# Second attention layer: causal masking moved from the tensor engine to a Pool pass over the exponentials, with the value refills and score/sum order rearranged

A Trainium2 kernel in raw Bass, reviewed for correctness before it was run.

## The reference

~~~python
import numpy as np
import jax
import jax.numpy as jnp
def _softmax(x, axis=-1):
    return jax.nn.softmax(x, axis=axis)
def _gelu(x):
    return jax.nn.gelu(x, approximate=True)
def _silu(x):
    return jax.nn.silu(x)
def _sigmoid(x):
    return jax.nn.sigmoid(x)
def _layernorm(x, axis=-1, eps=1e-05):
    m = jnp.mean(x, axis=axis, keepdims=True)
    v = jnp.var(x, axis=axis, keepdims=True)
    return (x - m) / jnp.sqrt(v + eps)
def _scatter_add(tgt, idx, src, axis=0):
    return tgt.at[idx].add(src)
def _segment_sum(src, seg, n):
    return jax.ops.segment_sum(src, seg, n)
kernel_name = 'mk_seq_postln_d2_jaxref_r8_158de6'
def setup_inputs(seed: int=0):
    np.random.seed(seed)
    _w = jnp.asarray
    def _L0_attn_setup():
        import jax, jax.numpy as jnp
        import numpy as np
        N_HEAD = 16
        POWER = 4
        key = jax.random.key(seed)
        k0, k1, k2 = jax.random.split(key, 3)
        B, T, C = (2, 256, 128)
        x = jax.random.normal(k0, (B, T, C), dtype=jnp.float32)
        W_attn = jax.random.normal(k1, (C, 3 * C), dtype=jnp.float32) * 0.02
        b_attn = jnp.zeros((3 * C,), dtype=jnp.float32)
        W_proj = jax.random.normal(k2, (C, C), dtype=jnp.float32) * 0.02
        b_proj = jnp.zeros((C,), dtype=jnp.float32)
        score_gain = jnp.asarray(4.0, dtype=jnp.float32)
        return {'x': x, 'W_attn': W_attn, 'b_attn': b_attn, 'W_proj': W_proj, 'b_proj': b_proj, 'score_gain': score_gain}
    _L0_attn_in = _L0_attn_setup()
    def _L0_ffn_setup():
        import jax, jax.numpy as jnp
        import numpy as np
        E = 16
        F_C = 2.0
        D = 128
        I = 4 * D
        IS = 2 * D
        B, S = (4, 128)
        key = jax.random.key(seed)
        ks = jax.random.split(key, 8)
        w = 0.02
        return {'hidden_states': jax.random.normal(ks[0], (B, S, D), dtype=jnp.float32), 'gate_w': jax.random.normal(ks[1], (E, D), dtype=jnp.float32) * w, 'Wg': jax.random.normal(ks[2], (E, I, D), dtype=jnp.float32) * w, 'Wu': jax.random.normal(ks[3], (E, I, D), dtype=jnp.float32) * w, 'Wd': jax.random.normal(ks[4], (E, D, I), dtype=jnp.float32) * w, 'Sg': jax.random.normal(ks[5], (IS, D), dtype=jnp.float32) * w, 'Su': jax.random.normal(ks[6], (IS, D), dtype=jnp.float32) * w, 'Sd': jax.random.normal(ks[7], (D, IS), dtype=jnp.float32) * w}
    _L0_ffn_in = _L0_ffn_setup()
    def _L1_attn_setup():
        import math
        import jax, jax.numpy as jnp
        import numpy as np
        D_MODEL = 128
        N_HEADS = 16
        D_K = D_MODEL // N_HEADS
        D_C = 32
        B, S = (2, 256)
        key = jax.random.key(seed)
        ks = jax.random.split(key, 7)
        sd = lambda fan_in: 1.0 / math.sqrt(fan_in)
        return {'x': jax.random.normal(ks[0], (B, S, D_MODEL), dtype=jnp.float32), 'W_dq': jax.random.uniform(ks[1], (D_MODEL, D_C), minval=-sd(D_MODEL), maxval=sd(D_MODEL), dtype=jnp.float32), 'W_uq': jax.random.uniform(ks[2], (D_C, N_HEADS * D_K), minval=-sd(D_C), maxval=sd(D_C), dtype=jnp.float32), 'W_dkv': jax.random.uniform(ks[3], (D_MODEL, D_C), minval=-sd(D_MODEL), maxval=sd(D_MODEL), dtype=jnp.float32), 'W_uk': jax.random.uniform(ks[4], (D_C, N_HEADS * D_K), minval=-sd(D_C), maxval=sd(D_C), dtype=jnp.float32), 'W_uv': jax.random.uniform(ks[5], (D_C, N_HEADS * D_K), minval=-sd(D_C), maxval=sd(D_C), dtype=jnp.float32), 'W_o': jax.random.uniform(ks[6], (N_HEADS * D_K, D_MODEL), minval=-sd(N_HEADS * D_K), maxval=sd(N_HEADS * D_K), dtype=jnp.float32)}
    _L1_attn_in = _L1_attn_setup()
    def _L1_ffn_setup():
        import jax, jax.numpy as jnp
        import numpy as np
        B, S, D, F, E, K = (4, 256, 128, 256, 8, 2)
        key = jax.random.key(seed)
        k0, k1, k2, k3, k4 = jax.random.split(key, 5)
        sD = 1.0 / np.sqrt(D).astype(np.float32)
        sF = 1.0 / np.sqrt(F).astype(np.float32)
        return {'hidden_states': jax.random.normal(k0, (B, S, D), jnp.float32), 'Wg': jax.random.normal(k1, (D, E), jnp.float32) * sD, 'W1': jax.random.normal(k2, (E, D, F), jnp.float32) * sD, 'W3': jax.random.normal(k3, (E, D, F), jnp.float32) * sD, 'W2': jax.random.normal(k4, (E, F, D), jnp.float32) * sF}
    _L1_ffn_in = _L1_ffn_setup()
    _d = {'L0_attn_x': _L0_attn_in['x'], 'L0_attn_W_attn': _L0_attn_in['W_attn'], 'L0_attn_b_attn': _L0_attn_in['b_attn'], 'L0_attn_W_proj': _L0_attn_in['W_proj'], 'L0_attn_b_proj': _L0_attn_in['b_proj'], 'L0_attn_score_gain': _L0_attn_in['score_gain'], 'L0_ffn_gate_w': _L0_ffn_in['gate_w'], 'L0_ffn_Wg': _L0_ffn_in['Wg'], 'L0_ffn_Wu': _L0_ffn_in['Wu'], 'L0_ffn_Wd': _L0_ffn_in['Wd'], 'L0_ffn_Sg': _L0_ffn_in['Sg'], 'L0_ffn_Su': _L0_ffn_in['Su'], 'L0_ffn_Sd': _L0_ffn_in['Sd'], 'L1_attn_W_dq': _L1_attn_in['W_dq'], 'L1_attn_W_uq': _L1_attn_in['W_uq'], 'L1_attn_W_dkv': _L1_attn_in['W_dkv'], 'L1_attn_W_uk': _L1_attn_in['W_uk'], 'L1_attn_W_uv': _L1_attn_in['W_uv'], 'L1_attn_W_o': _L1_attn_in['W_o'], 'L1_ffn_Wg': _L1_ffn_in['Wg'], 'L1_ffn_W1': _L1_ffn_in['W1'], 'L1_ffn_W3': _L1_ffn_in['W3'], 'L1_ffn_W2': _L1_ffn_in['W2']}
    _x0 = _d['L0_attn_x']
    _d['L0_attn_x'] = jax.random.normal(jax.random.fold_in(jax.random.key(seed), 1), (2, 1024, 128), dtype=_x0.dtype)
    del _x0
    return _d
def reference(L0_attn_x, L0_attn_W_attn, L0_attn_b_attn, L0_attn_W_proj, L0_attn_b_proj, L0_attn_score_gain, L0_ffn_gate_w, L0_ffn_Wg, L0_ffn_Wu, L0_ffn_Wd, L0_ffn_Sg, L0_ffn_Su, L0_ffn_Sd, L1_attn_W_dq, L1_attn_W_uq, L1_attn_W_dkv, L1_attn_W_uk, L1_attn_W_uv, L1_attn_W_o, L1_ffn_Wg, L1_ffn_W1, L1_ffn_W3, L1_ffn_W2):
    def _L0_attn_ref(x, W_attn, b_attn, W_proj, b_proj, score_gain):
        import jax, jax.numpy as jnp
        import numpy as np
        N_HEAD = 16
        POWER = 4
        B, T, C = x.shape
        H = N_HEAD
        D = C // H
        qkv = x @ W_attn + b_attn
        q, k, v = jnp.split(qkv, 3, axis=-1)
        to_heads = lambda t: t.reshape(B, T, H, D).transpose(0, 2, 1, 3)
        q, k, v = (to_heads(q), to_heads(k), to_heads(v))
        s = jnp.einsum('bhtd,bhsd->bhts', q, k)
        s = s - s.mean(axis=-1, keepdims=True)
        mad = jnp.abs(s).mean(axis=-1, keepdims=True) + 1e-06
        s = s / mad * score_gain
        causal = jnp.tril(jnp.ones((T, T), dtype=bool))
        s = jnp.where(causal[None, None], s, jnp.asarray(-1000.0, s.dtype))
        r = jnp.maximum(s, 0.0) ** POWER
        att = r / (r.sum(axis=-1, keepdims=True) + 1e-06)
        y = jnp.einsum('bhts,bhsd->bhtd', att, v)
        y = y.transpose(0, 2, 1, 3).reshape(B, T, C)
        return y @ W_proj + b_proj
    def _L0_ffn_ref(hidden_states, gate_w, Wg, Wu, Wd, Sg, Su, Sd):
        import jax, jax.numpy as jnp
        import numpy as np
        E = 16
        F_C = 2.0
        D = 128
        I = 4 * D
        IS = 2 * D
        B, S = (4, 128)
        b, s, d = hidden_states.shape
        T = b * s
        C = int(T * F_C / E)
        flat_x = hidden_states.reshape(T, d)
        logits = flat_x @ gate_w.T
        scores = jax.nn.softmax(logits, axis=-1).T
        topk_weight, topk_idx = jax.lax.top_k(scores, C)
        xg = flat_x[topk_idx]
        g = jnp.einsum('ecd,eid->eci', xg, Wg)
        u = jnp.einsum('ecd,eid->eci', xg, Wu)
        h = jax.nn.gelu(g, approximate=False) * u
        eo = jnp.einsum('eci,edi->ecd', h, Wd)
        eo = eo * topk_weight[..., None]
        flat_out = jnp.zeros_like(flat_x).at[topk_idx.reshape(-1)].add(eo.reshape(-1, d))
        out = flat_out.reshape(b, s, d)
        sg = hidden_states @ Sg.T
        su = hidden_states @ Su.T
        shared = jax.nn.gelu(sg, approximate=False) * su @ Sd.T
        return out + shared
    def _L1_attn_ref(x, W_dq, W_uq, W_dkv, W_uk, W_uv, W_o):
        import math
        import jax, jax.numpy as jnp
        import numpy as np
        D_MODEL = 128
        N_HEADS = 16
        D_K = D_MODEL // N_HEADS
        D_C = 32
        B, S = (2, 256)
        Bx, Sx, _ = x.shape
        c_q = x @ W_dq
        Q = (c_q @ W_uq).reshape(Bx, Sx, N_HEADS, D_K)
        c_kv = x @ W_dkv
        K = (c_kv @ W_uk).reshape(Bx, Sx, N_HEADS, D_K)
        V = (c_kv @ W_uv).reshape(Bx, Sx, N_HEADS, D_K)
        scores = jnp.einsum('bqhd,bkhd->bhqk', Q, K) / math.sqrt(D_K)
        causal = jnp.tril(jnp.ones((Sx, Sx), dtype=bool))
        scores = jnp.where(causal, scores, -jnp.inf)
        attn = jax.nn.softmax(scores, axis=-1)
        out = jnp.einsum('bhqk,bkhd->bqhd', attn, V).reshape(Bx, Sx, N_HEADS * D_K)
        return out @ W_o
    def _L1_ffn_ref(hidden_states, Wg, W1, W3, W2):
        import jax, jax.numpy as jnp
        import numpy as np
        B, S, D, F, E, K = (4, 256, 128, 256, 8, 2)
        b, s, d = hidden_states.shape
        e = Wg.shape[1]
        x = hidden_states.reshape(-1, d)
        t = x.shape[0]
        gates = jax.nn.softmax(x @ Wg, axis=-1)
        top_g, top_i = jax.lax.top_k(gates, K)
        top_g = top_g / top_g.sum(axis=-1, keepdims=True)
        w = jnp.zeros((t, e), x.dtype).at[jnp.arange(t)[:, None], top_i].add(top_g)
        gate_h = jax.nn.silu(jnp.einsum('td,edf->etf', x, W1))
        up = jnp.einsum('td,edf->etf', x, W3)
        y = jnp.einsum('etf,efd->etd', gate_h * up, W2)
        out = jnp.einsum('te,etd->td', w, y)
        return out.reshape(b, s, d)
    x = L0_attn_x
    x = _layernorm(x + _L0_attn_ref(x, L0_attn_W_attn, L0_attn_b_attn, L0_attn_W_proj, L0_attn_b_proj, L0_attn_score_gain), axis=-1)
    x = _layernorm(x + _L0_ffn_ref(x, L0_ffn_gate_w, L0_ffn_Wg, L0_ffn_Wu, L0_ffn_Wd, L0_ffn_Sg, L0_ffn_Su, L0_ffn_Sd), axis=-1)
    x = _layernorm(x + _L1_attn_ref(x, L1_attn_W_dq, L1_attn_W_uq, L1_attn_W_dkv, L1_attn_W_uk, L1_attn_W_uv, L1_attn_W_o), axis=-1)
    x = _layernorm(x + _L1_ffn_ref(x, L1_ffn_Wg, L1_ffn_W1, L1_ffn_W3, L1_ffn_W2), axis=-1)
    return x
_drawn_inputs = setup_inputs
def setup_inputs(seed=0):
    import zlib
    import numpy as np
    out = dict(_drawn_inputs(seed))
    spreads = {'L0_attn_b_attn': (0.0, 0.1), 'L0_attn_b_proj': (0.0, 0.1)}
    factors = {'L0_ffn_gate_w': 5.746,
     'L0_ffn_Wg': 7.765,
     'L0_ffn_Wu': 4.384,
     'L0_ffn_Wd': 4.185,
     'L1_attn_W_dq': 3.147,
     'L1_attn_W_uq': 3.197,
     'L1_attn_W_uk': 3.568}
    for name, (base, spread) in spreads.items():
        noise = np.random.default_rng([zlib.crc32(name.encode()), seed]).standard_normal(out[name].shape)
        drawn = base * np.exp(spread * noise) if base else spread * noise
        out[name] = jnp.asarray(drawn.astype(out[name].dtype))
    for name, factor in factors.items():
        out[name] = (out[name] * factor).astype(out[name].dtype)
    return out
~~~

## The kernel before

This version passed the check below.

Parts that the change does not touch are left out, as marked.

~~~python
from contextlib import ExitStack
import concourse.bass as bass
from concourse import mybir
F32 = mybir.dt.float32
BF16 = mybir.dt.bfloat16
F16 = mybir.dt.float16
I32 = mybir.dt.int32
U32 = mybir.dt.uint32
ALU = mybir.AluOpType
ACT = mybir.ActivationFunctionType
AX = mybir.AxisListType
P = 128
B = 2
T = 1024
NT = B * T // P
KT = T // P
H = 16
D = P // H
HQ = 4
NQ = B * H // HQ
BANK = 512
REP = 3
ROWS = REP * REP * D
VW = 32
EPS_LN = 1e-5
STEPS = [(0,)] + [(kt, KT - kt) for kt in range(1, KT // 2)] + [(KT // 2,)]
NS = len(STEPS)
POOL_HEADS = [3, 2, 3, 2, 2]
def pieces(s):
    out, at = [], 0
    for kt in STEPS[s]:
# ... lines 32 to 43 left out
def value_cuts(s):
    return [(kt, at + qa - kt * P, qa, qb) for kt, at, n in pieces(s)[0] for qa, qb in cut(kt * P, T, 0)]
def spread(main, extra):
    out, done = [], 0
    for n, item in enumerate(main):
# ... lines 49 to 53 left out
TAIL = [(i, hh) for i in range(KT - 1) for hh in range(HQ)]
TAIL_AT = [len(TAIL) * s // NS for s in range(NS + 1)]
def step_jobs(s):
    return spread([("c", hh) for hh in range(HQ)], [("u", n) for n in range(TAIL_AT[s], TAIL_AT[s + 1])])
JOBS = [(s, kind, n) for s in range(NS) for kind, n in step_jobs(s)]
NJ = len(JOBS)
STEP_AT = [[job[0] for job in JOBS].index(s) for s in range(NS)] + [NJ]
RELU_AT = {(s, n): j for j, (s, kind, n) in enumerate(JOBS) if kind == "c"}
NORM_AT = 2
TAIL_JOB = [j for j in range(NJ) if JOBS[j][1] == "u"]
TURN_AT, HELD, EVAC_AT = STEP_AT[2] + (2 - STEP_AT[2]) % 3, 6, STEP_AT[1] + 4
SLOT = [n % 3 if n < TURN_AT else (n - TURN_AT) % 2 if n < TURN_AT + HELD else (n - TURN_AT - HELD + 2) % 3
        for n in range(NJ)]
PREV = [max(m for m in range(-NJ, n) if SLOT[m % NJ] == SLOT[n]) for n in range(NJ)]
E0 = 16
I0 = 4 * P
CAP = 2 * B * T // E0
NH = CAP // P
IS = 2 * P
EB = P // E0
XW = P + E0
E1 = 8
TOP = 2
F1 = 2 * P
DC = 32
MROWS = ROWS + REP
NEG = -1e30
CH = B * T // BANK
CT = BANK // P
STACK_DMAS = REP + 1
SCORE_BITS = 30
ROUNDS = SCORE_BITS // 2
MAX_JOBS = [((0, CT * 2, 2), [(0, 0, P), (4, BANK, P)]), ((1, CT * 2, 2), [(1, 0, 2 * P), (5, BANK, 2 * P)]),
# ... lines 87 to 89 left out
MAX = [(hh, n) for hh in range(HQ) for n in range(len(MAX_JOBS))]
MAX_AT = [0, 0, 11, 23, 35, len(MAX)]
FIRST_TURN = 8
def build(nc, a, out):
    with ExitStack() as whole:
        def sem(name):
            return whole.enter_context(nc.semaphore(name))
        def dram(name, shape, dt):
            return nc.dram_tensor(name, shape, dt, kind="Internal").ap()
        def sb(name, shape, dt, scope=whole):
            return scope.enter_context(nc.sbuf_tensor(name, shape, dt))
# ... lines 101 to 105 left out
        causal_ps = [whole.enter_context(nc.psum_tensor(f"causal_ps{i}", [P, T], F32)) for i in range(2)]
        tail_ps = whole.enter_context(nc.psum_tensor("tail_ps", [P, T], F32))
        acc_ps = whole.enter_context(nc.psum_tensor("acc_ps", [P, T], F32))
# ... lines 109 to 111 left out
        X = sb("X", [P, NT, P], F32)
        XT = sb("XT", [P, NT * P], F32)
        Y = sb("Y", [P, B, KT, P], F32)
        ident = sb("ident", [P, P], F32)
        Z = sb("Z", [P, NT, P], F32)
# ... lines 117 to 121 left out
        YT = sb("YT", [P, 2, BANK], F32)
        pt = sb("pt", [P, 2, REP, T], BF16)
        VS = sb("VS", [P, 2, KT, HQ * VW], F32)
        A = ExitStack()
# ... lines 126 to 136 left out
        QS = sb("QS", [P, 2, HQ, T], BF16, A)
        KS = sb("KS", [P, 2, HQ, T], BF16, A)
# ... lines 139 to 177 left out
        M = ExitStack()
# ... lines 179 to 184 left out
        S = sb("S", [P, NT, E0], F32, M)
# ... lines 186 to 188 left out
        SC = sb("SC", [P, 2, P], F32, M)
# ... lines 190 to 224 left out
        G = sb("G", [P, 4, NH, XW], F32, M)
        w_tok = sb("w_tok", [P, 4, NH], F32, M)
        GT = sb("GT", [P, 2, CAP], F32, M)
        wg = sb("wg", [P, 4, I0], F32, M)
        wu = sb("wu", [P, 4, I0], F32, M)
        wd = sb("wd", [P, 4, I0], F32, M)
        act_e = sb("act_e", [P, 4, CAP], F32, M)
        hid_e = sb("hid_e", [P, 2, 4, CAP], F32, M)
        out_e = sb("out_e", [P, 2, NH, P], F32, M)
        M.close()
        N = ExitStack()
        w_down = sb("w_down", [P, 2 * DC], F32, N)
        w_up = sb("w_up", [2 * DC, 2, P], F32, N)
        latent = sb("latent", [2 * DC, B * T], F32, N)
        QM = sb("QM", [P, 2, HQ, T], BF16, N)
        KM = sb("KM", [P, 2, HQ, T], BF16, N)
        QE = sb("QE", [P, 2, HQ, T], BF16, N)
        KE = sb("KE", [P, 2, HQ, T], BF16, N)
        EX = sb("EX", [P, 2, HQ, T], F32, N)
        Esb = sb("Esb", [P, T], F32, N)
        projE = EX[:, :, :, :].rearrange("p a h t -> p (a h t)").rearrange("p (m t) -> p m t", t=T)
        mx = sb("mx", [P, 2, HQ, 12], F32, N)
        mxt = sb("mxt", [P, HQ, KT], F32, N)
        mparts = sb("mparts", [HQ * KT, REP, P], BF16, N)
        mrest = sb("mrest", [HQ * KT, P], F32, N)
        mask = sb("mask", [P, P], BF16, N)
        identb = sb("identb", [P, P], BF16, N)
        mask_f = sb("mask_f", [P, P], F32, N)
        den = sb("den", [P, KT * HQ], F32, N)
        N.close()
        F = ExitStack()
        gate1 = sb("gate1", [P, E1], F32, F)
        GG = sb("GG", [P, NT, E1], F32, F)
        rowF = sb("rowF", [P, 3, NT], F32, F)
        cmp_a = sb("cmp_a", [P, NT, E1, E1], F32, F)
        cmp_b = sb("cmp_b", [P, NT, E1, E1], F32, F)
        lower = sb("lower", [P, E1, E1], F32, F)
        rankF = sb("rankF", [P, NT, E1], F32, F)
        GW = sb("GW", [P, NT, E1], F32, F)
        WT = sb("WT", [P, E1, NT], F32, F)
        w1 = sb("w1", [P, 2, F1], F32, F)
        w3 = sb("w3", [P, 2, F1], F32, F)
        w2 = sb("w2", [P, 2, F1 // P, P], F32, F)
        act_f = sb("act_f", [P, 3, BANK], F32, F)
        hid_f = sb("hid_f", [P, 2, F1 // P, BANK], F32, F)
        F.close()
        ln_var = sem("ln_var")
        ln_std = sem("ln_std")
        ln_rec = sem("ln_rec")
        ln_stat = sem("ln_stat")
        ln_x = sem("ln_x")
        res_in = sem("res_in")
        yt_full = sem("yt_full")
        yt_sb = sem("yt_sb")
        out_full = sem("out_full")
        z_sb = sem("z_sb")
        xt_full = sem("xt_full")
# ... lines 282 to 308 left out
        gathered = [sem(f"gathered{k}") for k in range(4)]
        weights = [sem(f"weights{k}") for k in range(4)]
        g_turned = sem("g_turned")
        g_sb = sem("g_sb")
        up_full = sem("up_full")
        gelu_done = sem("gelu_done")
        hid_done = sem("hid_done")
        down_full = sem("down_full")
        out_sb = sem("out_sb")
        idx_ready = sem("idx_ready")
        scattered = sem("scattered")
        z_in = [sem(f"z_in{n}") for n in range(CH)]
        w2_in = sem("w2_in")
        lat_full = sem("lat_full")
        lat_sb = sem("lat_sb")
        max_in = [sem(f"max_in{i}") for i in range(2)]
        exp_in = [sem(f"exp_in{i}") for i in range(2)]
        ones_set = sem("ones_set")
        max_full = sem("max_full")
        max_done = sem("max_done")
        mx_ready = sem("mx_ready")
        mx_full = sem("mx_full")
        m_sb = sem("m_sb")
        m_chain = sem("m_chain")
        m_out = sem("m_out")
        exp_full = sem("exp_full")
        exp_done = sem("exp_done")
        exp_summed = sem("exp_summed")
        e_out = sem("e_out")
        e_turned = sem("e_turned")
        e_normed = sem("e_normed")
        e_chain = sem("e_chain")
        f_gate_in = sem("f_gate_in")
        f_logits = sem("f_logits")
        f_max = sem("f_max")
        f_exp = sem("f_exp")
        f_win = [sem(f"f_win{i}") for i in range(2)]
        f_up = sem("f_up")
        f_act = sem("f_act")
        f_hid = sem("f_hid")
        f_y = sem("f_y")
        f_acc = sem("f_acc")
        block = whole.enter_context(nc.Block())
        def at_least(eng, s, value):
            if not isinstance(value, int) or value > 0:
                eng.wait_ge(s, value)
        def maxima(par, n, scores, reduce, op, **how):
            hh, c = MAX[n]
            (o0, step, cnt), groups = MAX_JOBS[c]
            w = groups[0][2]
            return reduce(mx[:, par, hh, o0:o0 + step * (cnt - 1) + 1:step],
                          scores[:, 0:cnt * w].rearrange("p (c w) -> p c w", w=w), AX.X, op, **how)
        @block.sync
        def _(sp):
            sp.dma_start(w_attn[:, 0:2 * P], a["w_qk"]).then_inc(w_in, 16)
# ... lines 364 to 464 left out
            with sp.Fori(0, NQ // 2 - 2) as j:
                for par in range(2):
                    sp.wait_ge(max_full, len(MAX) * (2 * j + 1 + par))
                    load_max(j + 2, par)
                    store_max(2 * j + 2 + par)
                    sp.wait_ge(exp_summed, NS * (2 * j + 1 + par))
                    load_exp(j + 1, par)
            for par in range(2):
                store_max(NQ - 2 + par)
                sp.wait_ge(exp_summed, NS * (NQ - 3 + par))
                load_exp(NQ // 2 - 1, par)
            sp.wait_ge(e_normed, NQ)
# ... lines 477 to 494 left out
        def _(pe):
# ... lines 496 to 514 left out
            pe.wait_ge(consts, 2)
            def fill(g, par, j):
                s, kind, n = JOBS[j]
                at_least(pe, drained, NJ * g + PREV[j] + 1)
# ... lines 519 to 533 left out
            def sums(g, par, s, powered):
# ... lines 535 to 554 left out
                return [lambda k=k: group(k) for k in range(len(cuts))]
            def turn(g, last=False):
                pe.wait_ge(acc_out, g + 1)
                pe.wait_ge(drained, NJ * (g + 1) + (PREV[TURN_AT + HELD] + 1 if not last else 0))
                for i in range(KT):
                    mm = pe.transpose(tail_ps[:, i * P:(i + 1) * P], Ysb[:, i * P:(i + 1) * P], ident[:, :])
                mm.then_inc(turned, 1)
            def quad(g, k, par, first=False):
                pe.wait_ge(stack_in[par], 16 * STACK_DMAS * (k + 1))
                for s in range(NS):
# ... lines 565 to 702 left out
            def expert_down(j, k):
# ... lines 704 to 710 left out
                mm.then_inc(down_full, 1)
            def four_experts(j, first=False, last=False):
                for k in range(4):
                    expert_up(j, k)
# ... lines 715 to 755 left out
                    if diag:
                        mm = pe.matmul(slot[:, at + w - P:at + w], mask[:, :], identb[:, :],
                                       start=False, stop=True, skip_group_check=True)
                    at += w
                return mm
            def max_job(g, par, n):
                at_least(pe, max_done, len(MAX) * (g - 2) + n - 1)
                if n < 2:
                    at_least(pe, m_sb, g)
                    at_least(pe, e_normed, g - 2)
                row_scores(tail_ps[:, n % 2 * BANK:(n % 2 + 1) * BANK], par, n).then_inc(max_full, 1)
            def first_job(g, i):
                i += len(MAX) * g
                at_least(pe, first_max, i - 5)
                row_scores(banks[i % 6], g, i % len(MAX)).then_inc(first_full, 1)
                if i == len(MAX) + FIRST_TURN - 1:
                    turn_max(0, acc_ps)
            def turn_max(g, slot=tail_ps):
                pe.wait_ge(mx_ready, g + 1)
                pe.transpose(slot[0:HQ * KT, 0:P], mxt[:, :, :], ident[:, :]).then_inc(mx_full, 1)
            def exp_scores(g, par, s, hh):
                cuts = score_cuts(s)
                def one(n):
                    kt, c0, c1, q0 = cuts[n]
                    if n == 0:
                        at_least(pe, exp_done, HQ * NS * g + HQ * s + hh - 1)
                    mm = pe.matmul(causal_ps[hh % 2][:, c0:c1], KE[0:MROWS, par, hh, kt * P:(kt + 1) * P],
                                   QE[0:MROWS, par, hh, q0:q0 + c1 - c0], start=True, stop=q0 != kt * P,
                                   skip_group_check=True)
                    if q0 == kt * P:
                        mm = pe.matmul(causal_ps[hh % 2][:, c0:c0 + P], identb[:, :], mask[:, :],
                                       start=False, stop=True, skip_group_check=True)
                    if n == len(cuts) - 1:
                        mm.then_inc(exp_full, 1)
                return [(c1 - c0, lambda n=n: one(n)) for n, (_, c0, c1, _) in enumerate(cuts)]
            def exp_sums(g, par, s):
                rp, cuts = (par + s) % 2, value_cuts(s)
                def group(k):
                    kt, c0, qa, qb = cuts[k]
                    if k == 0:
                        pe.wait_ge(exp_done, HQ * NS * g + HQ * (s + 1))
                        if s == 0:
                            at_least(pe, e_out, g)
                            pe.wait_ge(v_ready, NQ + g + 1)
                    for hh in range(HQ):
                        mm = pe.matmul(acc_ps[hh * VW:(hh + 1) * VW, qa:qb], VS[:, par, kt, hh * VW:(hh + 1) * VW],
                                       EX[:, rp, hh, c0:c0 + qb - qa], start=(kt == 0),
                                       stop=(kt == STEPS[-2 if qb <= BANK else -1][0]), tile_position=(0, hh * VW))
                    if k == len(cuts) - 1:
                        mm.then_inc(exp_summed, 1)
                return [(2 * (qb - qa), lambda k=k: group(k)) for k, (_, _, qa, qb) in enumerate(cuts)]
            def turn_exp(g):
                pe.wait_ge(e_out, g + 1)
                for i in range(KT):
                    mm = pe.transpose(tail_ps[:, i * P:(i + 1) * P], Esb[:, i * P:(i + 1) * P], ident[:, :])
                mm.then_inc(e_turned, 1)
            def run_all(jobs):
                for _, job in jobs:
                    job()
            def among(jobs, extra):
                out, done, passed, total = [], 0, 0, sum(w for w, _ in jobs)
                for w, job in jobs:
                    while done < len(extra) and passed + w / 2 >= total * (done + 0.5) / len(extra):
                        out.append(extra[done])
                        done += 1
                    out.append((w, job))
                    passed += w
                return out + extra[done:]
            def max_part(g, par, s):
                return [(0, lambda n=n: max_job(g, par, n)) for n in range(MAX_AT[s], MAX_AT[s + 1])]
            pe.wait_ge(masks_ready, 5)
            for g in range(2):
                pe.wait_ge(max_in[g], 16 * STACK_DMAS)
                for i in range(len(MAX)):
                    first_job(g, i)
            pe.wait_ge(first_max, 2 * len(MAX))
            def exp_quad(g, k, par, with_max, first=False, turn_maxima=True):
                pe.wait_ge(exp_in[par], 16 * (STACK_DMAS + 1) * (k + 1))
                if with_max:
                    pe.wait_ge(max_in[par], 16 * STACK_DMAS * (k + 2))
                for hh in range(2):
                    run_all(exp_scores(g, par, 0, hh))
                if first:
                    turn_max(1, acc_ps)
                    pe.wait_ge(m_sb, 2)
                else:
                    if turn_maxima:
                        turn_max(g + 1)
                    run_all(exp_sums(g - 1, 1 - par, NS - 1))
                run_all(exp_scores(g, par, 0, 2))
                if not first:
                    pe.wait_ge(m_sb, g + 2 if turn_maxima else NQ)
                    at_least(pe, e_normed, g - 1)
                    turn_exp(g - 1)
                run_all(exp_scores(g, par, 0, 3))
                for s in range(1, NS):
                    jobs = [cut for hh in range(HQ) for cut in exp_scores(g, par, s, hh)]
                    jobs = spread(jobs, exp_sums(g, par, s - 1))
                    run_all(among(jobs, max_part(g + 2, par, s)) if with_max else jobs)
            exp_quad(0, 0, 0, True, first=True)
            exp_quad(1, 0, 1, True)
            with pe.Fori(1, NQ // 2 - 1) as j:
                exp_quad(2 * j, j, 0, True)
                exp_quad(2 * j + 1, j, 1, True)
            exp_quad(NQ - 2, NQ // 2 - 1, 0, False)
            exp_quad(NQ - 1, NQ // 2 - 1, 1, False, turn_maxima=False)
            run_all(exp_sums(NQ - 1, 1, NS - 1))
            pe.wait_ge(e_normed, NQ - 1)
            turn_exp(NQ - 1)
            project(1)
            pe.wait_ge(f_gate_in, 16)
            turn_x(2, lambda n: route(n, gate1, E1, f_logits))
            pe.wait_ge(f_max, 1)
            KF = F1 // P
            def ffn_up(e, k, n, first):
                for m in range(KF):
                    c = CH * KF * e + KF * n + m
                    ring = (KF * n + m) % 2
                    if not (first and n == 0):
                        pe.wait_ge(f_hid, c - 1)
                    for w, o in ((w1, 0), (w3, 1)):
                        mm = pe.matmul(banks[2 * ring + o], w[:, k, m * P:(m + 1) * P],
                                       XT[:, n * BANK:(n + 1) * BANK], start=True, stop=True)
                    mm.then_inc(f_up, 1)
            def ffn_down(e, k, n, first):
# ... lines 881 to 901 left out
        def _(act):
# ... lines 903 to 934 left out
            def evacuate(g):
                act.wait_ge(step_summed, NS * (g + 1))
                at_least(act, turned, g)
                act.activation(Ysb[:, :], acc_ps[:, :], ACT.Copy).then_inc(acc_out, 1)
            def quad(g, par, first=False):
                for j in range(NJ):
                    if j == EVAC_AT and not first:
# ... lines 942 to 954 left out
            def deviation(layer, n):
                act.wait_ge(ln_var, CH * layer + n + 1)
                act.activation(spread_sb[:, 0, n * CT:(n + 1) * CT], mean_var[:, n * CT:(n + 1) * CT, 1], ACT.Sqrt,
                               bias=eps_ln[:, 0:1]).then_inc(ln_std, 1)
            def copy_xt(layer, n):
                act.wait_ge(xt_full, CH * layer + n + 1)
# ... lines 961 to 996 left out
            def exps_of(g, par, s, hh):
# ... lines 998 to 1001 left out
                act.activation(EX[:, rp, hh, 0:width], causal_ps[hh % 2][:, 0:width], ACT.Exp,
                               scale=float(D) ** -0.5).then_inc(exp_done, 1)
            def exp_evacuate(g):
                act.wait_ge(exp_summed, NS * (g + 1))
                at_least(act, e_turned, g)
                act.activation(Esb[:, :], acc_ps[:, :], ACT.Copy).then_inc(e_out, 1)
            def exp_quad(g, par, first=False):
                for s in range(NS):
                    for hh in range(HQ):
# ... lines 1011 to 1025 left out
            KF = F1 // P
# ... lines 1027 to 1038 left out
        def _(dve):
            chained = [0]
            def link(ins):
                ins.then_inc(dve_chain, 1)
                chained[0] += 1
                dve.wait_ge(dve_chain, chained[0])
# ... lines 1045 to 1053 left out
            link(dve.reciprocal(gain_inv[:, :], gain[:, :]))
            def take_rests(layer, b, rests, values=None):
                for n in range(REP - 1):
                    for m in range(2):
# ... lines 1058 to 1061 left out
            for b in range(B):
                q, k = proj[:, 2 * b, :], proj[:, 2 * b + 1, :]
                dve.wait_ge(proj_full, 2 * b + 1)
                dve.tensor_scalar(q, causal_ps[0][:, :], b_cols[:, 0:1], gain_sign[:, :],
                                  ALU.add, ALU.mult).then_inc(rest_done, 1)
                dve.wait_ge(proj_full, 2 * b + 2)
                link(dve.tensor_scalar(k, causal_ps[1][:, :], b_cols[:, 1:2], 0.0, ALU.add, ALU.add,
                                       accum_out=k_sum[:, :]))
                link(dve.tensor_scalar(k_mean[:, :], k_sum[:, :], 1.0 / T, None, ALU.mult))
                dve.tensor_scalar(k, k, k_mean[:, :], None, ALU.subtract).then_inc(rest_done, 1)
                take_rests(0, b, proj)
                dve.wait_ge(v_full, b + 1)
                dve.tensor_tensor(Y[:, b, :, :], tail_ps[:, :].rearrange("p (i c) -> p i c", c=P),
                                  b_v[:, :].unsqueeze(1).broadcast_to([P, KT, P]), ALU.add).then_inc(v_sb, 1)
            dve.wait_ge(upto_ready, 2)
            def square(g, par, s):
                rp, width = (par + s) % 2, pieces(s)[1]
                at_least(dve, step_summed, NS * g + s - 1)
                for h0 in (0, 2):
# ... lines 1081 to 1084 left out
                    for kt, at, _ in pieces(s)[0]:
                        ins = dve.tensor_tensor(R4[:, rp, h0:h0 + 2, at:at + P], R4[:, rp, h0:h0 + 2, at:at + P],
                                                upto[:, :].unsqueeze(1).broadcast_to([P, 2, P]), ALU.mult)
                    ins.then_inc(mask_done, 1)
            def fourth(g, par, s):
                rp, width, h0 = (par + s) % 2, pieces(s)[1], POOL_HEADS[s]
# ... lines 1091 to 1098 left out
            def normalise(k, par):
# ... lines 1100 to 1102 left out
                dve.wait_ge(turned, g + 1)
                def then(ins):
                    ins.then_inc(dve_chain, 1)
                    step[0] += 1
                    dve.wait_ge(dve_chain, base + per * g + step[0])
                base, per, step = chained[0], 7, [0]
                then(dve.tensor_tensor(sums, got[:, :, :, D + 1], tails[:, par, :, :], ALU.add))
# ... lines 1110 to 1115 left out
                dve.tensor_tensor(y_of(k, par), got[:, :, :, 0:D],
                                  w.unsqueeze(3).broadcast_to([P, KT, HQ, D]), ALU.mult).then_inc(normed, 1)
            def quad(k, par, first=False):
                g = 2 * k + par
                for s in range(NS):
# ... lines 1121 to 1131 left out
            def residual(layer, n):
                dve.wait_ge(out_full, CH * layer + n + 1)
                dve.tensor_tensor(Z[:, n * CT:(n + 1) * CT, :], X[:, n * CT:(n + 1) * CT, :],
                                  banks[2 + n % 2].rearrange("p (i d) -> p i d", d=P), ALU.add).then_inc(z_sb, 1)
                dve.wait_ge(z_sb, CH * layer + n + 1)
            def moments(layer, n):
                for i in range(n * CT, (n + 1) * CT):
                    dve.bn_stats(stats[:, i, :], Z[:, i, :]).then_inc(ln_stat, 1)
                for i in range(n * CT, (n + 1) * CT):
                    dve.wait_ge(ln_stat, NT * layer + i + 1)
                    ins = dve.bn_aggr(mean_var[:, i, :], stats[:, i, :])
                ins.then_inc(ln_var, 1)
            def standardise(layer, n):
                dve.wait_ge(ln_std, CH * layer + n + 1)
                dve.reciprocal(spread_sb[:, 1, n * CT:(n + 1) * CT], spread_sb[:, 0, n * CT:(n + 1) * CT]).then_inc(ln_rec, 1)
                dve.wait_ge(ln_rec, CH * layer + n + 1)
                for i in range(n * CT, (n + 1) * CT):
                    ins = dve.tensor_scalar(X[:, i, :], Z[:, i, :], mean_var[:, i, 0:1], spread_sb[:, 1, i:i + 1],
                                            ALU.subtract, ALU.mult)
                ins.then_inc(ln_x, 1)
            def layer_norm(layer, ready):
                for n in range(CH + 1):
# ... lines 1154 to 1176 left out
            sc_all = SC[:, :, :].rearrange("p h t -> p (h t)")
            def search_round(r, between=None):
                for c in range(1, 4):
                    ins = dve.tensor_scalar(over[:, 2 * P * (c - 1):2 * P * c], sc_all, cand[:, c:c + 1].bitcast(F32), 0.0,
                                            ALU.is_ge, ALU.add, accum_out=count[:, c:c + 1])
                ins.then_inc(counted, 1)
                dve.tensor_scalar(two_bits[:, :], two_bits[:, :], 2, None, ALU.logical_shift_right).then_inc(search, 1)
                if between:
                    between()
                dve.wait_ge(totalled, r + 1)
                dve.scalar_tensor_tensor(reached[:, :], banks[0][:, 0:4], CAP - 0.5, cand[:, :].bitcast(F32),
                                         ALU.is_ge, ALU.mult).then_inc(search, 1)
                dve.wait_ge(search, 4 * r + 2)
                dve.tensor_reduce(thr[:, :].bitcast(F32), reached[:, :], AX.X, ALU.max).then_inc(search, 1)
# ... lines 1191 to 1239 left out
            for q in range(2):
# ... lines 1241 to 1243 left out
                for h in range(NH):
                    ins = dve.tensor_tensor(turned_l[:, q, h, :, :], own_hi[:, :, :],
                                            lists[:, q, h * 8:(h + 1) * 8].unsqueeze(1).broadcast_to([P, 16, 8]),
                                            ALU.mult)
            ins.then_inc(list_sb, 1)
            dve.wait_ge(idx_full, 1)
            dve.tensor_copy(idx[:, :, :].rearrange("p (q e) h -> p q h e", q=2),
# ... lines 1251 to 1266 left out
            def weigh(j, k):
# ... lines 1268 to 1270 left out
                for h in range(NH):
                    ins = dve.tensor_scalar(out_e[:, k % 2, h, :], banks[6 + k % 2][:, h * P:(h + 1) * P],
                                            w_tok[:, k, h:h + 1], None, ALU.mult)
                ins.then_inc(out_sb, 1)
            def four_experts(j, first=False, last=False):
                for k in range(4):
                    hidden(j, k)
# ... lines 1278 to 1302 left out
            def parts_of_max(g, par):
# ... lines 1304 to 1314 left out
                src = (acc_ps if isinstance(g, int) and g < 2 else tail_ps)[0:HQ * KT, 0:P]
                def then(n, ins):
                    ins.then_inc(m_chain, 1)
                    dve.wait_ge(m_chain, 4 * g + n)
                then(1, dve.tensor_copy(mparts[:, 0, :], src))
# ... lines 1320 to 1338 left out
            parts_of_max(1, 1)
            def max_quad(k, par, first=False):
                g = 2 * k + par
                if not first:
# ... lines 1343 to 1364 left out
            KF = F1 // P
# ... lines 1366 to 1388 left out
            def add_up(e, n, first):
# ... lines 1390 to 1392 left out
                for i in range(CT):
# ... lines 1394 to 1396 left out
                    ins = dve.scalar_tensor_tensor(Z[:, t, :], banks[4 + n % 2][:, i * P:(i + 1) * P], w, before_it[:, t, :],
                                                   ALU.mult, ALU.add)
                ins.then_inc(f_acc, 1)
            def expert1(e, first=False, last=False):
                if not first:
                    hidden1(e, 0, first)
# ... lines 1403 to 1416 left out
        def _(pool):
            pool.wait_ge(consts, 1)
            pool.affine_select(out=ident[:, :], in_=ident[:, :], compare_op=ALU.is_equal, fill=0.0, base=0,
                               pattern=[[-1, P]], channel_multiplier=1).then_inc(consts, 1)
            pool.memset(upto[:, :], 1.0).then_inc(upto_ready, 1)
            pool.wait_ge(upto_ready, 1)
            pool.affine_select(out=upto[:, :], in_=upto[:, :], compare_op=ALU.is_ge, fill=0.0, base=0,
                               pattern=[[1, P]], channel_multiplier=-1).then_inc(upto_ready, 1)
            pool.memset(VS[:, :, :, :], 0.0).then_inc(upto_ready, 1)
            pool.wait_ge(upto_ready, 3)
            pool.memset(VS[:, :, :, :].rearrange("p a i (h w) -> p (a i h) w", w=VW)[:, :, D:D + 1], 1.0
                        ).then_inc(upto_ready, 1)
            def take_v(k, par):
                heads = slice(HQ * D * k, HQ * D * (k + 1)) if isinstance(k, int) else bass.ds(k * (HQ * D), HQ * D)
                pool.tensor_copy(VS[:, par, :, :].rearrange("p i (h w) -> p i h w", w=VW)[:, :, :, 0:D],
                                 Y[:, par, :, heads].rearrange("p i (h d) -> p i h d", d=D)).then_inc(v_ready, 1)
            def quad(g, par, after=None):
                for s in range(NS):
                    if s == 3 and after is not None:
# ... lines 1436 to 1438 left out
                    for h0, h1 in ((0, 2), (2, POOL_HEADS[s])):
                        if h0 < h1:
                            pool.wait_ge(mask_done, 2 * NS * g + 2 * s + h0 // 2 + 1)
                            ins = pool.tensor_tensor(R4[:, rp, h0:h1, 0:width], R4[:, rp, h0:h1, 0:width],
                                                     R4[:, rp, h0:h1, 0:width], ALU.mult)
                    ins.then_inc(fourth_pool, 1)
            pool.wait_ge(x_in, 16)
            pool.wait_ge(w_in, 16 * 7)
            pool.tensor_tensor(X[:, :, :], X[:, :, :], YT[:, 0, 0:P].unsqueeze(1).broadcast_to([P, NT, P]),
                               ALU.add).then_inc(res_in, 1)
            pool.wait_ge(upto_ready, 4)
            pool.wait_ge(v_sb, 1)
# ... lines 1451 to 1459 left out
            pool.wait_ge(normed, NQ)
            def link(n, ins):
                ins.then_inc(pool_chain, 1)
                pool.wait_ge(pool_chain, n)
            pool.iota(iota_i[:, :], pattern=[[0, P // E0], [1, E0]], base=0, channel_multiplier=0)
# ... lines 1465 to 1469 left out
            pool.affine_select(out=before_e[:, :], in_=same_e[:, :], compare_op=ALU.is_gt, fill=0.0, base=0,
                               pattern=[[1, P]], channel_multiplier=-1).then_inc(masks_ready, 1)
            link(18, pool.memset(rank_a[:, 0:P], 1.0))
            pool.affine_select(out=before_t[:, :], in_=rank_a[:, 0:P], compare_op=ALU.is_gt, fill=0.0, base=0,
                               pattern=[[1, P]], channel_multiplier=-1).then_inc(masks_ready, 1)
            link(19, pool.affine_select(out=own_e[:, :, :], in_=own_e[:, :, :], compare_op=ALU.is_ge, fill=0.0, base=0,
                                        pattern=[[-16, 8], [0, 16]], channel_multiplier=1))
# ... lines 1477 to 1499 left out
            def scatter(j, k):
# ... lines 1501 to 1508 left out
                for h in range(NH):
                    pool.indirect_dma_start(out=moe_rows, in_=out_e[:, k % 2, h, :], in_offset=None,
                                            out_offset=bass.IndirectOffsetOnAxis(ap=idx_out[:, k, h:h + 1].bitcast(U32), axis=0),
                                            compute_op=ALU.add).then_inc(scattered, 16)
            ORDER = [("g", 0), ("g", 1), ("s", 0), ("g", 2), ("s", 1), ("g", 3), ("s", 2), ("s", 3)]
            def scat_at(j, k):
# ... lines 1515 to 1523 left out
            pool.wait_ge(sh_out, 16 * CH)
            def four_experts(j):
                for n, (kind, k) in enumerate(ORDER):
                    if kind == "g":
                        pool.wait_ge(g_sb, 4 * j + k + 1)
                        gather(4 * j + 4 + k, k)
                        pool.wait_ge(idx_ready, 4 + 8 * j + n + 1)
                        carry_waits()
                        fetch(k)
                    else:
                        scatter(j, k)
            four_experts(0)
            with pool.Fori(1, E0 // 4 - 1) as j:
                four_experts(j)
            for k in range(4):
                scatter(E0 // 4 - 1, k)
            pool.wait_ge(w2_in, 16 * 6)
            pool.tensor_copy(identb[:, :], ident[:, :])
            link(33, pool.memset(mask_f[:, :], 0.0))
            pool.affine_select(out=mask[:, :], in_=mask_f[:, :], compare_op=ALU.is_ge, fill=NEG, base=0,
                               pattern=[[1, P]], channel_multiplier=-1).then_inc(masks_ready, 1)
            pool.wait_ge(masks_ready, 5)
            pool.memset(KE[64:96, :, :, :], 1.0).then_inc(ones_set, 1)
            pool.wait_ge(ones_set, 1)
            for par in range(2):
                pool.wait_ge(v_sb, B + par + 1)
                take_v(0, par)
            with pool.Fori(0, NQ // 2 - 1) as j:
                for par in range(2):
                    pool.wait_ge(exp_summed, NS * (2 * j + par + 1))
                    take_v(j + 1, par)
            pool.wait_ge(e_normed, NQ)
            link(34, pool.memset(lower[:, :, :], 1.0))
            pool.affine_select(out=lower[:, :, :], in_=lower[:, :, :], compare_op=ALU.is_gt, fill=0.0, base=0,
                               pattern=[[1, E1], [-1, E1]], channel_multiplier=0).then_inc(masks_ready, 1)
def _column_major(a):
    return a.reshape(a.shape[0], -1, HQ, D).transpose(0, 1, 3, 2).reshape(a.shape[0], -1)
_INS = {
    "x": ("L0_attn_x", lambda a: a.reshape(B * T, P)),
    "xT": ("L0_attn_x", lambda a: a.reshape(B * T, P).T),
    "w_qk": ("L0_attn_W_attn", lambda a: _column_major(a[:, 0:2 * P])),
    "w_v": ("L0_attn_W_attn", lambda a: a[:, 2 * P:3 * P]),
    "b_attn": ("L0_attn_b_attn", lambda a: a),
    "b_cols": ("L0_attn_b_attn", lambda a: _column_major(a[None, 0:2 * P]).reshape(2, P).T),
    "w_proj": ("L0_attn_W_proj", lambda a: a),
    "b_proj": ("L0_attn_b_proj", lambda a: a),
    "gain": ("L0_attn_score_gain", lambda a: a.reshape(1)),
    "gate_t": ("L0_ffn_gate_w", lambda a: a.T),
    "wg_t": ("L0_ffn_Wg", lambda a: a.transpose(0, 2, 1)),
    "wu_t": ("L0_ffn_Wu", lambda a: a.transpose(0, 2, 1)),
    "wd_t": ("L0_ffn_Wd", lambda a: a.transpose(0, 2, 1)),
    "sg_t": ("L0_ffn_Sg", lambda a: a.T),
    "su_t": ("L0_ffn_Su", lambda a: a.T),
    "sd_t": ("L0_ffn_Sd", lambda a: a.T),
    "w_dq": ("L1_attn_W_dq", lambda a: a),
    "w_uq": ("L1_attn_W_uq", lambda a: _column_major(a)),
    "w_dkv": ("L1_attn_W_dkv", lambda a: a),
    "w_uk": ("L1_attn_W_uk", lambda a: _column_major(a)),
# ... lines 1582 to 1588 left out
def kernel(**inputs):
# ... lines 1590 to 1594 left out
    for name, (source, lay) in _INS.items():
        arr = _np.ascontiguousarray(lay(_np.asarray(inputs[source])))
        arrays[f"in_{name}"] = arr
        aps[name] = nc.dram_tensor(f"in_{name}", arr.shape, mybir.dt.from_np(arr.dtype), kind="ExternalInput").ap()
    out = nc.dram_tensor("out_x", (B * T, P), F32, kind="ExternalOutput").ap()
# ... lines 1600 to 1603 left out
~~~

## The change

The causal mask of the second attention layer was added to every diagonal score block by an extra matmul with `identb` and `mask`. The new version drops those matmuls, lets the exponential run on the unmasked diagonal block, and has the Pool engine zero the later keys in `EX` with `affine_select`, counted by a new semaphore `exp_masked`. The value sums wait for `exp_masked` instead of `exp_done`. At least two score cuts of each step are issued before the sums so that the tensor engine has work while Pool masks, and the refills of `VS` move inside the Pool pass.

~~~diff
--- before.py
+++ after.py
@@ -250,8 +250,9 @@
         mask = sb("mask", [P, P], BF16, N)
         identb = sb("identb", [P, P], BF16, N)
         mask_f = sb("mask_f", [P, P], F32, N)
         den = sb("den", [P, KT * HQ], F32, N)
+        holder = sb("holder", [P, 1], F32, N)
         N.close()
         F = ExitStack()
         gate1 = sb("gate1", [P, E1], F32, F)
         GG = sb("GG", [P, NT, E1], F32, F)
@@ -332,8 +333,9 @@
         m_chain = sem("m_chain")
         m_out = sem("m_out")
         exp_full = sem("exp_full")
         exp_done = sem("exp_done")
+        exp_masked = sem("exp_masked")
         exp_summed = sem("exp_summed")
         e_out = sem("e_out")
         e_turned = sem("e_turned")
         e_normed = sem("e_normed")
@@ -779,22 +781,18 @@
                     kt, c0, c1, q0 = cuts[n]
                     if n == 0:
                         at_least(pe, exp_done, HQ * NS * g + HQ * s + hh - 1)
                     mm = pe.matmul(causal_ps[hh % 2][:, c0:c1], KE[0:MROWS, par, hh, kt * P:(kt + 1) * P],
-                                   QE[0:MROWS, par, hh, q0:q0 + c1 - c0], start=True, stop=q0 != kt * P,
-                                   skip_group_check=True)
-                    if q0 == kt * P:
-                        mm = pe.matmul(causal_ps[hh % 2][:, c0:c0 + P], identb[:, :], mask[:, :],
-                                       start=False, stop=True, skip_group_check=True)
+                                   QE[0:MROWS, par, hh, q0:q0 + c1 - c0], start=True, stop=True)
                     if n == len(cuts) - 1:
                         mm.then_inc(exp_full, 1)
                 return [(c1 - c0, lambda n=n: one(n)) for n, (_, c0, c1, _) in enumerate(cuts)]
             def exp_sums(g, par, s):
                 rp, cuts = (par + s) % 2, value_cuts(s)
                 def group(k):
                     kt, c0, qa, qb = cuts[k]
                     if k == 0:
-                        pe.wait_ge(exp_done, HQ * NS * g + HQ * (s + 1))
+                        pe.wait_ge(exp_masked, HQ * NS * g + HQ * (s + 1))
                         if s == 0:
                             at_least(pe, e_out, g)
                             pe.wait_ge(v_ready, NQ + g + 1)
                     for hh in range(HQ):
@@ -849,9 +847,9 @@
                     turn_exp(g - 1)
                 run_all(exp_scores(g, par, 0, 3))
                 for s in range(1, NS):
                     jobs = [cut for hh in range(HQ) for cut in exp_scores(g, par, s, hh)]
-                    jobs = spread(jobs, exp_sums(g, par, s - 1))
+                    jobs = jobs[:2] + spread(jobs[2:], exp_sums(g, par, s - 1))
                     run_all(among(jobs, max_part(g + 2, par, s)) if with_max else jobs)
             exp_quad(0, 0, 0, True, first=True)
             exp_quad(1, 0, 1, True)
             with pe.Fori(1, NQ // 2 - 1) as j:
@@ -1547,12 +1545,28 @@
             pool.wait_ge(ones_set, 1)
             for par in range(2):
                 pool.wait_ge(v_sb, B + par + 1)
                 take_v(0, par)
-            with pool.Fori(0, NQ // 2 - 1) as j:
-                for par in range(2):
-                    pool.wait_ge(exp_summed, NS * (2 * j + par + 1))
-                    take_v(j + 1, par)
+            def hide_later(g, par, after=None):
+                for s in range(NS):
+                    for hh in range(HQ):
+                        pool.wait_ge(exp_done, HQ * NS * g + HQ * s + hh + 1)
+                        pool.tensor_tensor(holder[:, :], eps_ln[:, :], eps_ln[:, :], ALU.add)
+                        for _, at, _ in pieces(s)[0]:
+                            diag = EX[:, (par + s) % 2, hh, at:at + P]
+                            ins = pool.affine_select(out=diag, in_=diag, compare_op=ALU.is_ge, fill=0.0, base=0,
+                                                     pattern=[[1, P]], channel_multiplier=-1)
+                        ins.then_inc(exp_masked, 1)
+                    if s == 1 and after is not None:
+                        pool.wait_ge(exp_summed, NS * g)
+                        take_v(after, 1 - par)
+            hide_later(0, 0)
+            hide_later(1, 1, after=1)
+            with pool.Fori(1, NQ // 2 - 1) as j:
+                hide_later(2 * j, 0, after=j)
+                hide_later(2 * j + 1, 1, after=j + 1)
+            hide_later(NQ - 2, 0, after=NQ // 2 - 1)
+            hide_later(NQ - 1, 1)
             pool.wait_ge(e_normed, NQ)
             link(34, pool.memset(lower[:, :, :], 1.0))
             pool.affine_select(out=lower[:, :, :], in_=lower[:, :, :], compare_op=ALU.is_gt, fill=0.0, base=0,
                                pattern=[[1, E1], [-1, E1]], channel_multiplier=0).then_inc(masks_ready, 1)
~~~

## The check

The check is the build for the chip, then a run in the instruction-level simulator with its race detector on. The run must end, and the outputs must be finite and agree with the reference within bounds. The ways it can end:

A. it passes
B. a data race: two accesses to the same memory (SBUF, PSUM or DRAM) that nothing orders, a PSUM bank conflict among them
C. a semaphore race: a wait that different increments can meet, or an increment or clear that is not ordered with a wait and can change what the wait sees
D. deadlock or hang: instructions wait on each other for ever, whether the build finds the cycle, the simulator stops, or the run times out
E. NaN or inf turns up in an output or on the way
F. wrong values: finite, but they differ from the reference by more than the check allows
G. a read of memory that was never written or still holds another tile's data, or an access out of bounds
H. the build refuses the kernel: no space, an operand or instruction that the hardware rules do not allow, or a check of the builder such as low-precision accumulation
I. the chip stops the program with an error

## The review, before the run

**EX: ACT writes, Pool edits in place, PE reads.**
- Pool waits `exp_done >= HQ*NS*g + HQ*s + hh + 1`, exactly the increment of that exponential.
- PE waits `exp_masked >= HQ*NS*g + HQ*(s+1)`. Pool adds one per (g, s, hh): 20 per quad, 160 in all, so the count matches.
- With two pieces only the second select increments. The L0 Pool code relies on the same in-order completion (`ins.then_inc(fourth_pool, 1)` after two multiplies).
- Columns off the diagonal reach PE transitively: ACT, `exp_done`, Pool, `exp_masked`.
- ACT's reuse of `EX` two steps later should still be held by `exp_summed`, which now follows the masks. That wait is in omitted lines, but the change does not touch it.

**Mask geometry.** Partition is key and free index is query. `pattern=[[1, P]], channel_multiplier=-1, is_ge` keeps query >= key, as `upto` and `mask` do. `at` from `pieces(s)` is the diagonal start, the same use as in `square`.

**PSUM.** Each score cut is now one closed matmul, `start=True, stop=True`. A later start in the same bank clears bits but not data, and nothing accumulates there. Reuse of `causal_ps` still waits on `exp_done`.

**VS refills.** `take_v(after, 1 - par)` runs in quad g for quad g+1, after `exp_summed >= NS*g`, so quad g-1 has finished with that half.
- Quads 0 and 1 are filled first.
- `hide_later(1)` fills quad 2, the loop over j = 1, 2 fills quads 3 to 6, and `hide_later(NQ-2)` fills quad 7.
- `v_ready` reaches `NQ+g+1` in order.

**Deadlock.**
- In step s PE issues at least two cuts, then waits for the masks of s-1. Those need only exponentials of s-1, whose scores are already issued.
- ACT's wait for the sums of s-2 refers to work issued during step s-1.
- Pool's wait for `exp_summed >= NS*g` comes after the masks of step 1. The last sums of g-1 need only masks that Pool gave in the previous quad. No cycle.
- In the last step there are four cuts, so `jobs[2:]` still holds two and `spread` has somewhere to put the sums.

**Numerics.** The maximum stays causal, because `row_scores` keeps its mask matmul. A future key can therefore exceed it before `exp`. From the input factors the scaled scores have a standard deviation near 4. The worst early rows give differences around 40 to 55, below the fp32 limit near 88. The select then replaces the large finite values with zero.

**Space and scope.** `holder` is the last tensor of N, so no other N tensor moves. The following F scope is about 31 KB and ends well below it. No earlier tensor covers that address. `eps_ln` serves as an ACT bias in every layer, so it is written. Its declaration is not shown, so its [P, 1] shape is assumed.

**Least trusted place.** `pool.tensor_tensor(holder[:, :], eps_ln[:, :], eps_ln[:, :], ALU.add)` writes the same bytes 160 times. Between head hh and hh+1 Pool waits only on `exp_done`, which says nothing about Pool's own earlier write. This is a write after write on one engine, same partitions and same value.
- On the chip each core takes its own partitions in order, so it is harmless.
- A detector that wants a semaphore between any two writes would object. The older code orders such pairs: `VS` is zeroed, waited for, then given its ones, and `over` gets three separate slices.
- Nothing reads `holder`, and the kernel already trusts Pool to complete in order. This suspicion is not fully closed by a line of code, but it is the only one left.

A 0.57, B 0.27, C 0.02, D 0.04, E 0.02, F 0.03, G 0.01, H 0.03, I 0.01

Forecast: A

## The result

The version failed with a data race.

~~~text
RaceCondition: Single-core race (core 0)
WRITE(holder) without proper synchronization with prior op WRITE(holder) which is Pool instruction #242, but this WRITE is only synchronized with Pool instructions through #239.
Prior Instruction I-9500 :  PL TensorTensor wait:S[exp_done]>=1 out=[dt.float32@holder_set:[[1, 128], [1, 1]]] in=[dt.float32@eps_ln_set:[[1, 128], [1, 1]], dt.float32@eps_ln_set:[[1, 128], [1, 1]]] op=AluOpType.add 
Current Instruction I-9503 :  PL TensorTensor wait:S[exp_done]>=2 out=[dt.float32@holder_set:[[1, 128], [1, 1]]] in=[dt.float32@eps_ln_set:[[1, 128], [1, 1]], dt.float32@eps_ln_set:[[1, 128], [1, 1]]] op=AluOpType.add 
~~~

## The repair

A later version passed the same check. Against the failing version:

~~~diff
--- before.py
+++ after.py
@@ -245,19 +245,19 @@
         projE = EX[:, :, :, :].rearrange("p a h t -> p (a h t)").rearrange("p (m t) -> p m t", t=T)
         mx = sb("mx", [P, 2, HQ, 12], F32, N)
         mxt = sb("mxt", [P, HQ, KT], F32, N)
         mparts = sb("mparts", [HQ * KT, REP, P], BF16, N)
         mrest = sb("mrest", [HQ * KT, P], F32, N)
         mask = sb("mask", [P, P], BF16, N)
         identb = sb("identb", [P, P], BF16, N)
         mask_f = sb("mask_f", [P, P], F32, N)
         den = sb("den", [P, KT * HQ], F32, N)
-        holder = sb("holder", [P, 1], F32, N)
+        holder = sb("holder", [P, 2, NS, HQ], F32, N)
         N.close()
         F = ExitStack()
         gate1 = sb("gate1", [P, E1], F32, F)
         GG = sb("GG", [P, NT, E1], F32, F)
         rowF = sb("rowF", [P, 3, NT], F32, F)
         cmp_a = sb("cmp_a", [P, NT, E1, E1], F32, F)
         cmp_b = sb("cmp_b", [P, NT, E1, E1], F32, F)
         lower = sb("lower", [P, E1, E1], F32, F)
         rankF = sb("rankF", [P, NT, E1], F32, F)
@@ -1544,19 +1544,19 @@
             pool.memset(KE[64:96, :, :, :], 1.0).then_inc(ones_set, 1)
             pool.wait_ge(ones_set, 1)
             for par in range(2):
                 pool.wait_ge(v_sb, B + par + 1)
                 take_v(0, par)
             def hide_later(g, par, after=None):
                 for s in range(NS):
                     for hh in range(HQ):
                         pool.wait_ge(exp_done, HQ * NS * g + HQ * s + hh + 1)
-                        pool.tensor_tensor(holder[:, :], eps_ln[:, :], eps_ln[:, :], ALU.add)
+                        pool.tensor_tensor(holder[:, par, s, hh:hh + 1], eps_ln[:, :], eps_ln[:, :], ALU.add)
                         for _, at, _ in pieces(s)[0]:
                             diag = EX[:, (par + s) % 2, hh, at:at + P]
                             ins = pool.affine_select(out=diag, in_=diag, compare_op=ALU.is_ge, fill=0.0, base=0,
                                                      pattern=[[1, P]], channel_multiplier=-1)
                         ins.then_inc(exp_masked, 1)
                     if s == 1 and after is not None:
                         pool.wait_ge(exp_summed, NS * g)
                         take_v(after, 1 - par)
             hide_later(0, 0)
~~~

## Which parts matter

Each of these was run through the same check:

- only the part of the repair at lines 254 to 254 (from `holder = sb("holder", [P, 1], F32, N)`) of the failing version: was refused by the build ("AssertionError: tensor_tensor free size mismatch: AP[0] has 40 elements per partition, AP[1] has 1 elements per partition /   line 1614, in kernel: build(nc, aps, out) /   line 1414, in build: @block.gpsimd")
- only the part of the repair at lines 1553 to 1553 (from `pool.tensor_tensor(holder[:, :], eps_ln[:, :], eps_ln[:, :], ALU.add)`) of the failing version: was refused by the build ("IndexError: too many indices for AP: access pattern is 2-dimensional, but 4 were indexed /   line 1614, in kernel: build(nc, aps, out) /   line 1414, in build: @block.gpsimd")

## Why

The fault is the pair of lines

`holder = sb("holder", [P, 1], F32, N)`

`pool.tensor_tensor(holder[:, :], eps_ln[:, :], eps_ln[:, :], ALU.add)`

`holder` has one element per partition, and the add runs once for every (g, s, hh). Every run writes the same bytes, and none carries a `then_inc`. Between one run and the next Pool waits on `exp_done`, which ACT increments; after step 1 of a quad with a refill it also waits on `exp_summed`, which PE increments.

The message names the first overlapping pair. Its waits, `exp_done>=1` and `exp_done>=2`, come from `HQ * NS * g + HQ * s + hh + 1` at g=0, s=0 with hh=0 and hh=1. So these are the first two heads of `hide_later(0, 0)`.

For the detector, the second write could be ordered after the first only if `exp_done>=2` implied that Pool had finished the first. It does not:

- The first Pool increment after the first write is `ins.then_inc(exp_masked, 1)` on the head's select. Pool never waits on `exp_masked`.
- The waiter on it is PE, at the start of `exp_sums`, with the value 4 for quad 0, step 0.
- In code order PE issues the scores of all four heads of step 0 before it reaches that wait. `exp_quad(0, 0, 0, True, first=True)` runs no earlier sums, and step 1 begins with `jobs[:2]`.

The scores behind `exp_done>=2` are therefore issued whether or not Pool has done anything in `hide_later`. The tool says the same: the second write is synchronized with Pool "only ... through #239", and the first write is #242. Which wait supplies #239 is not settled.

The repair has two lines, and both belong to it. `[P, 2, NS, HQ]` gives 2·5·4 = 40 elements per partition. `holder[:, par, s, hh:hh + 1]` gives each (par, s, hh) its own. Run alone, each line was refused by the build: the declaration alone for a mismatch of 40 elements against 1, the index alone for indexing a 2-dimensional tensor with four indices. Those runs show only that the two lines are halves of one edit.

With 40 slots, a slot is next written two quads later, and that pair has an ordering path. Before PE issues the scores of quad g+2 it has run all of quad g's `exp_sums`, and so has waited for all of quad g's `exp_masked` increments. Each increment follows that head's `holder` write on Pool. The path then goes through `exp_full`, ACT (whose wait on it is in omitted lines) and `exp_done` back to Pool. So the repair removes the unordered overlap; it does not merely hide it from the check.

In the printed code nothing reads `holder`. Dropping the add should also remove this race (not run). What else the add contributes, for timing or for the placement of the wait, is not settled by the evidence.

## On a chip

Probably only the checker objects. The Trainium skill's "GPSIMD Engine Reference" says each Pool core serves its own 16 partitions and goes on to the next instruction after finishing its share of the last, so both writes to a given byte come from one core. In the printed code nothing reads `holder`, so even a swap of the two writes of the same value would change no output; no chip run is shown.

## The review in hindsight

The review found the exact line, the engine and the kind of hazard, and said that a detector wanting a semaphore between any two writes would object. It gave B 0.27 and still forecast A.

The step that went wrong is "Nothing reads `holder`, and the kernel already trusts Pool to complete in order." The first half bears on harm, not on whether two writes are ordered. The second half stretches a precedent. The example behind it, the increment after two multiplies into `fourth_pool`, covers `h0:h1` slices that do not overlap. It shows that one increment may stand for earlier instructions on the same engine, not that two overlapping writes may go without a wait.

The closer precedent was in the review itself: `VS` is zeroed, then `pool.wait_ge(upto_ready, 3)`, then its ones are written. Those are also two Pool writes to the same bytes, and the passing version puts a wait on Pool's own increment between them. Set beside `holder`, which has no such wait, it pointed to B. The review had already noted that `exp_done` says nothing about Pool's earlier write.

Nothing contradicted the rest: the repair touches neither the mask, nor the counts, nor the refills, and the repaired version passed. The pass does not confirm the estimated margins under Numerics.

## What to carry to other kernels

A scratch destination that no one reads is still a written buffer: if a loop on Pool writes it again, the race detector wants an ordering path from the earlier write, even on the same engine with the same value, as seen here. For the detector, a wait on another engine's semaphore orders the two only if that engine's increment came, directly or through other engines, after a wait on the first write's completion, so trace the chain back in code order. An increment that covers several disjoint writes is no precedent for two overlapping ones. Where each write is given its own slot, check that the slot's next use falls after a chain of waits that passes through the earlier write's completion.
